# A change to a kernel

A Trainium2 kernel in raw Bass. Each change is traced through the code before it is run; then its result is given, and at the end why.

## The inputs

The reference program's inputs, by name, type and shape:

~~~text
x: float32 [8, 256, 256]
ctx_2048: float32 [8, 77, 512]
mask_BxS2_ik0: int32 [8, 77]
mask_BxS2_if0: int32 [8, 77]
L0_xattn_b: float32 [1]
L0_ffn_gate_w: float32 [256, 8]
L0_ffn_Wg: float32 [8, 256, 704]
L0_ffn_Wu: float32 [8, 256, 704]
L0_ffn_Wd: float32 [8, 704, 256]
L0_ffn_Sg: float32 [256, 352]
L0_ffn_Su: float32 [256, 352]
L0_ffn_Sd: float32 [352, 256]
L1_xattn_W_in: float32 [256, 256]
L1_xattn_b_in: float32 [256]
L1_xattn_g_res: float32 [256]
L1_xattn_g_init: float32 [512]
L1_ffn_gate_w: float32 [32, 256]
L1_ffn_e_bias: float32 [32]
L1_ffn_up_w: float32 [32, 128, 256]
L1_ffn_down_w: float32 [32, 256, 128]
L1_ffn_shared_up_w: float32 [512, 256]
L1_ffn_shared_down_w: float32 [256, 512]
~~~

## The kernel

This version passes the check below. Parts that the changes do not touch are left out, as marked.

~~~python
from contextlib import ExitStack
import numpy as np
import concourse.bass as bass
from concourse import mybir
F32 = mybir.dt.float32
BF16 = mybir.dt.bfloat16
I32 = mybir.dt.int32
U32 = mybir.dt.uint32
ALU = mybir.AluOpType
ACT = mybir.ActivationFunctionType
AX = mybir.AxisListType
P = 128
B, S, D = 8, 256, 256
NT = B * S // P
NG = NT // 4
GB = (0, 4, 8, 12, NT)
# ... lines 17 to 19 left out
E0, I0, IS0 = 8, 704, 352
IR = 64
E1 = 32
NBLK = NT * 2 + E0 - 1
WE = 4 * I0 + 6 * D
WSH = 4 * IS0 + 3 * D
SC = 4
TOPK = 6
RW = 300
RW0, TRASH0 = D + 4, NBLK * P + P
RK, RC, RT6 = D, D + 8, D + 40
# ... lines 31 to 37 stand in the diff
RSQ_SCALE = 64.0 / 9.0
CI = 0
CL = CI + P
CT = CL + 77
CT2 = CT + 77
CIO = CT2 + 512
CTC = CIO + NBLK
CJ = CTC + 2
CTR = CJ + 1
CIM = CTR + P
CLO = CIM + 16
CT6 = CLO + 64
CT0 = CT6 + NT
CWR = CT0 + NT
NC_ = CWR + 32
# ... lines 53 to 106 left out
class Lane:
    def __init__(self, e, signals):
        self.e, self.s, self.dry = e, signals, isinstance(e, Dry)
        self.count, self.met, self.order, self.copy, self.last = {}, {}, {}, None, None
    def up(self, name, key, by):
# ... lines 112 to 117 left out
        self.last = (name, *key)
        self.s.at[self.copy, name, key] = n
        return self.s.sem(home), by
    def mark(self, name, *key):
        return self.up(name, key, 1)
    def land(self, name, *key):
        return self.up(name, key, 16)
    def wait_ge(self, name, *key):
        if any(isinstance(k, int) and k < 0 for k in key):
            return
        value = self.s.at.get((self.copy, name, key), self.s.at.get((None, name, key)))
        if value is None:
            if not self.dry:
                raise KeyError((self.copy, name, key))
            return
        home = SHARED.get(name, name)
        if self.met.get(home, 0) < value:
            self.met[home] = value
            self.e.wait_ge(self.s.sem(home), value)
# ... lines 137 to 158 left out
def bc(ap, n):
    return ap.unsqueeze(len(ap.shape)).broadcast_to([*ap.shape, n])
# ... lines 161 to 171 left out
BLOCKS = (35, 36, 37, 38, NBLK)
SPLIT = EARLY + BLOCKS[0] - 3
# ... lines 174 to 176 left out
GROUP = {i: g for g in range(NR) for i in range(GB[g], GB[g + 1])}
ROWS = {n: [] for n in range(NT + 7)}
for i_ in range(NT):
    ROWS[9 + i_ if i_ < 8 else (16, 17, 17, 18)[i_ - 8] if i_ < 12 else 13 + i_ // 2].append(i_)
ROUTED = {}
# ... lines 182 to 225 left out
def build(nc, x, ctxt, vb, mask, plT, b0, gate0, w0, w0s, winT, b_in, g_res, g_init, gate1, e_bias, w1, consts, out):
# ... lines 227 to 235 left out
    with ExitStack() as st:
        def alloc(st, name, shape, dt=F32):
            return st.enter_context(nc.sbuf_tensor(name, shape, dt))
# ... lines 239 to 241 left out
        X = sb("X", [P, NT, D])
        CC = sb("CC", [P, NC_])
# ... lines 244 to 259 left out
        XT = sb("XT", [P, 2, 2, P])
# ... lines 261 to 263 left out
        PR = sb("PR", [P, 2, NT])
        SLOT = sb("SLOT", [P, 2, NT], U32)
        TAB = sb("TAB", [1, NBLK + 1], I32)
        PB = st.enter_context(nc.psum_tensor("PB", [P, 8, 512], F32))
        ident = CC[:, CI:CI + P]
        WS = sb("WS", [P, WSH])
        WK = sb("WK", [P, 5152])
# ... lines 271 to 275 left out
        ROOM = MEM[:, 23808:36904]
        CX = ROOM[0:KV, 0:4096].rearrange("k (b d) -> k b d", b=B)
        A = ROOM[:, 4096:8320]
        XNA = ROOM[:, 8320:12480].rearrange("p (t d) -> p t d", t=NT)
# ... lines 280 to 305 left out
        LG0 = WK[:, 0:128].rearrange("p (t e) -> p t e", t=NT)
        m8 = WK[:, 128:256].rearrange("p (t e) -> p t e", t=NT)
        i8 = WK[:, 256:384].bitcast(U32).rearrange("p (t e) -> p t e", t=NT)
        if_ = WK[:, 384:512].rearrange("p (t e) -> p t e", t=NT)
        A1 = WK[:, 1280:1408].rearrange("p (t e) -> p t e", t=NT)
        A2 = WK[:, 1408:1536].rearrange("p (t e) -> p t e", t=NT)
        MM = WK[:, 1536:1600].bitcast(BF16).rearrange("p (t e) -> p t e", t=NT)
        TT = WK[:, 1600:1728].rearrange("p (t e) -> p t e", t=NT)
# ... lines 314 to 316 left out
        SF = WK[:, 1752:1784].rearrange("p (k t) -> p k t", k=2)
        T1 = WK[:, 1784:1912]
        T2 = A[0:1, 256:256 + NBLK * 32].rearrange("p (i e) -> p i e", e=32)
        LOWER = WK[:, 1912:2168].rearrange("p (g e f) -> p g e f", g=4, e=8)
        PAGE_I, PAGE_S = (WK[:, a:a + 32].bitcast(I32) for a in (2316, 2348))
        PAGE_U = WK[:, 2380:2420]
        PAGE_G = WK[:, 2452:2460]
        PAGE_N, PAGE_L, PAGE_B, PAGE_V, PAGE_O, PAGE_Z, PAGE_F, PAGE_D, PAGE_E = (
            WK[:, a:a + 32].rearrange("p (g e) -> p g e", g=4)
            for a in (2420, 2460, 2492, 2524, 2556, 2588, 2620, 2652, 2684))
        PAGE_T = WK[:, 2716:2724]
        TF = WK[0:1, 2224:2224 + NBLK + 1]
        XS = WK[:, 1536:1536 + 3 * RW0].rearrange("p (a d) -> p a d", a=3)
        SGB = WK[:, 512:512 + 768]
        HB = WK[:, 3020:3020 + 1536].rearrange("p (a c) -> p a c", a=2)
        XLATE = WK[:, 4556:5068].rearrange("p (a d) -> p a d", a=2)
# ... lines 333 to 338 left out
        XR = MEM[:, 27904:27904 + NT * RW].rearrange("p (t c) -> p t c", t=NT)
        GY = MEM[:, 32704:34752].rearrange("p (a k d) -> p a k d", a=4, k=2)
        XQ = MEM[:, 34752:35776].rearrange("p (a d) -> p a d", a=4)
# ... lines 342 to 367 left out
        SCAN = MB1[:, 1424:1568].rearrange("p (a c) -> p a c", a=3)
        EV = MB1[:, 832 + 8:840 + 8]
        PAGES = EV[0:1, 5:6].bitcast(I32)
        Y6 = [MEM[:, a + 1536 * k:a + 1536 * k + 1536] for a, m in ((23808, 5), (0, 6)) for k in range(m)]
        def iota(n, m=NT):
            return CC[:, CIO:CIO + n].unsqueeze(1).broadcast_to([P, m, n])
# ... lines 374 to 380 stand in the diff
            return (packed[b // 4] >> (5 * (b % 4))) & (E1 - 1)
        def ctx_of(b):
            return "in_ctx1" if b > 1 else "in_ctx0"
        def pe_program(q):
            e = q.e
            def job_row(u):
# ... lines 387 to 389 left out
                for b in range(4):
                    t = e.matmul(PB[:, 7, b * KV:(b + 1) * KV], PLB[:, 4 * u + b, :], CC[0:KV, CT:CT + KV],
# ... lines 392 to 404 left out
            def job_dp(k):
# ... lines 406 to 408 left out
                q.wait_ge("dpa", k - 1)
                e.matmul(PB[0:KV, 7, :], CC[0:KV, CL:CL + KV], HP[:, k % 2, :, :].rearrange("k b d -> k (b d)"),
                         start=True, stop=True).then_inc(*q.mark("dp", k))
            jobs = {0: [(job_row, 0)], 1: [(job_row, 1)], 6: [(job_cnt, 0)], 7: [(job_cnt, 1)], 8: [(job_cnt, 2)],
                    10: [(job_cnt, 3)], 13: [(job_dp, 0)], 14: [(job_dp, 1)], 15: [(job_dp, 2)], 16: [(job_dp, 3)]}
            def queries(i, routed):
# ... lines 415 to 417 left out
                q.wait_ge("xtr", routed[1])
# ... lines 419 to 421 left out
                if i % 2 == 0:
# ... lines 423 to 425 left out
                    q.wait_ge("xtr", routed[0])
# ... lines 427 to 430 left out
            def scores(i):
                q.wait_ge("xt", i)
                q.wait_ge("kb", i // 2)
                q.wait_ge("s1", i - 1)
                for c in range(2):
                    t = e.matmul(PB[:, 2 + c, 0:4 * KV], XT[:, i % 2, c, :],
                                 KB[:, i // 2 % 2, c, :, :].rearrange("p h k -> p (h k)"), start=True, stop=True)
                t.then_inc(*q.mark("scores", i))
            def turn_probs(i):
                q.wait_ge("ex", i)
                q.wait_ge("pt", i - 1)
                q.wait_ge("set", "pad")
                for c in range(5):
                    t = e.transpose(PB[:, 4 + c // 4, (c % 4) * P:(c % 4 + 1) * P], SSW[:, i % 2, c * P:(c + 1) * P], ident)
                t.then_inc(*q.mark("tp", i))
            def values(i):
                q.wait_ge("pt", i)
                q.wait_ge(f"in_v{min(i // 4, 1)}")
                q.wait_ge("o1", i - 1)
                for c in range(5):
                    t = e.matmul(PB[:, 6, HEADS[c][0] * 33:(HEADS[c][-1] + 1) * 33], PT[:, c * P:(c + 1) * P],
                                 VB[:, i // 2, VCOL[c]:VCOL[c + 1]], start=(c == 0), stop=(c == 4), skip_group_check=True)
                t.then_inc(*q.mark("pv", i))
            def router_turn(i, n):
                k = i % 2
                q.wait_ge("xnb", i)
                q.wait_ge(*(("xt", min(n, NT - 1)) if k else ("kb", min(n, NT - 1) // 2)))
                q.wait_ge("xtr", i - 2)
                for c in range(2):
                    t = e.transpose(PB[:, k, 256 + c * P:256 + (c + 1) * P], XNA[:, i, c * P:(c + 1) * P], ident)
                t.then_inc(*q.mark("rt", i))
            def router(i, n):
                q.wait_ge("xtr", i)
                q.wait_ge("in_sm", 3)
                q.wait_ge("o1", min(n - 4, NT - 1))
                if n > NT + 4:
                    q.wait_ge("lgc", 0)
                for c in range(2):
# ... lines 469 to 491 stand in the diff
                    q.wait_ge(*busy[k])
            def turn_x(n, nb):
                kind, i = item(n, nb)
                src = XS[:, i % 3, :] if kind == "b" else XNA[:, i, :] if i < EARLY else XLATE[:, i % 2, :]
                if kind == "b":
                    q.wait_ge(f"xs{i % 3}", i)
# ... lines 498 to 508 stand in the diff
                    if i == 0:
                        q.wait_ge("in_dw", 1)
                    q.wait_ge("tab")
                    regs[i] = e.value_load(TAB[0:1, i:i + 1], min_val=0, max_val=E0 - 1)
                    o = up_out(n)
                    for m in range(2):
                        q.wait_ge("xtb", n)
                        q.wait_ge(f"uw{m}{i % (3 - m)}", i)
                        q.wait_ge("h", n - 2)
                        for c in range(7 - 3 * m):
                            to = (c + 8 * m) * P
                            for k in range(2):
                                t = e.matmul(o[:, to:to + P], UPW[m][i % (3 - m)][:, k, c * P:(c + 1) * P],
                                             XT[:, n % 2, k, :], start=(k == 0), stop=(k == 1))
                        t.then_inc(*q.mark(f"up{m}", n))
# ... lines 524 to 540 stand in the diff
                for g, k in steps_of(n, nb):
                    if not late and k in (1, 2, 3, 4) and n + 1 < EARLY + nb + LATE:
                        q.wait_ge("xtb", n + 1)
# ... lines 544 to 546 left out
            def down(n, nb):
                kind, i = item(n, nb)
                base, nch = 4 * IS0, 6 if kind == "b" else 3
                q.wait_ge("h", n)
                q.wait_ge("y", n - 1)
                idle(7)
                for j in range(nch):
                    m = IS0 - 2 * P if kind == "s" and j == 2 else P
                    w = (DW[:, bass.ds(regs[i], 1), j * D:(j + 1) * D].rearrange("p e c -> p (e c)") if kind == "b"
                         else WS[:, base + j * D:base + (j + 1) * D])
                    t = e.matmul(PB[:, 7, 0:D], HB[0:m, n % 2, j * P:(j + 1) * P], w[0:m, :],
                                 start=(j == 0), stop=(j == nch - 1))
                t.then_inc(*q.mark("dn", n))
            def mid(g, name, b6=2, b7=3):
# ... lines 561 to 571 left out
                if name == "wi":
                    q.wait_ge("win", 1)
                    q.wait_ge("dpa", 3)
# ... lines 575 to 606 left out
                if name == "rank":
# ... lines 608 to 613 left out
                    for i in range(4):
                        t = e.matmul(PB[:, b7, (i + 1) * 32:160], ONB[:],
                                     smb[:, i, :].unsqueeze(1).broadcast_to([P, 4 - i, 32]), start=False,
# ... lines 617 to 619 left out
                if name == "pages":
                    q.wait_ge("d2")
                    q.wait_ge("set1", "ones")
                    idle(3)
                    e.matmul(PB[:, 3, 0:P], ONF, D2, start=True, stop=True).then_inc(*q.mark("pages"))
            def block_iteration(n, nb):
                if n + 1 < EARLY + nb + LATE:
# ... lines 627 to 634 stand in the diff
            e.matmul(PB[:, 5, 0:128], TRB[:], MM.rearrange("p t e -> p (t e)"), start=True, stop=False,
                     skip_group_check=True)
            for i in range(NT):
                if i + 1 < NT:
                    e.matmul(PB[:, 5, (i + 1) * 8:128], ONB[:], MM[:, i, :].unsqueeze(1).broadcast_to([P, NT - 1 - i, 8]),
                             start=False, stop=False, skip_group_check=True)
                t = e.matmul(PB[:, 5, 128 + 8 * (i // 4):160], ONB[:],
# ... lines 642 to 651 stand in the diff
                c, g = UNITS[n]
                lo, hi = GB[g] * P, GB[g + 1] * P
                q.wait_ge("in_w1s")
# ... lines 655 to 657 left out
                for k in range(2):
                    t = e.matmul(PB[:, n % 2, 0:hi - lo], W1S[:, c, k * P:(k + 1) * P], XTA[:, k, lo:hi],
# ... lines 660 to 729 left out
            def end1(c):
# ... lines 731 to 733 left out
                for i in range(8, NT, 2):
# ... lines 735 to 743 left out
                    e.matmul(o, ident, X[:, i, :], start=False, stop=True).then_inc(*q.mark("sum", i))
            q.copies(number1, [2 * n for n in PAIRS], end1)
        def act_program(q):
# ... lines 747 to 752 left out
            def normed(i):
                q.wait_ge("norm1", (0, 1, 3, 3)[i // 4])
                q.wait_ge("tq", i - 2)
                e.activation(XN[:, i % 2, :], X[:, i, :], ACT.Identity, bias=BX[:, i:i + 1],
                             scale=R2[:, i:i + 1]).then_inc(*q.mark("xn", i))
            def turned_queries(i):
                q.wait_ge("tq", i)
                q.wait_ge("scores", i - 2)
                e.activation(XT[:, i % 2, :, :].rearrange("p c t -> p (c t)"), PB[:, 1, 0:D], ACT.Copy).then_inc(
                    *q.mark("xt", i))
                if i % 2 == 0:
# ... lines 764 to 766 left out
                    q.wait_ge("scores", 2 * b - 3)
# ... lines 768 to 772 left out
            def turned_probs(i):
                q.wait_ge("tp", i)
                q.wait_ge("pv", i - 1)
                e.activation(PT, PB[:, 4:6, :].rearrange("p u c -> p (u c)")[:, 0:5 * P], ACT.Copy).then_inc(
                    *q.mark("pt", i))
            def turned_rows(i):
                q.wait_ge("rt", i)
                q.wait_ge("lg", i - 2)
                e.activation(XTR[:, i % 2, :, :].rearrange("p c t -> p (c t)"), PB[:, i % 2, 256:512],
                             ACT.Copy).then_inc(*q.mark("xtr", i))
            def router_rows(i):
                q.wait_ge("norm2", i // 4)
                e.activation(XNA[:, i, 0:D], X[:, i, :], ACT.Identity, bias=BX[:, i:i + 1],
                             scale=RS[:, i:i + 1]).then_inc(*q.mark("xnb", i))
            def exponentials(i):
                q.wait_ge("s2", i)
                s = SS[:, i % 2, :, :]
                e.activation(s, s, ACT.Exp).then_inc(*q.mark("ex", i))
            def patches(k):
# ... lines 792 to 817 stand in the diff
                q.wait_ge("up0", n)
                q.wait_ge("h", n - 1)
                if kind == "b":
                    o = up_out(n)
                    e.activation(SGB[:, 0:5 * P], o[:, 0:5 * P], ACT.Silu)
                    e.activation(SGB[P - IR:P, 5 * P:6 * P], o[0:IR, 5 * P:6 * P], ACT.Silu).then_inc(*q.mark("sg", n))
                else:
                    bg, w = shared_banks(n, nb)[0], IS0 - 2 * P
                    e.activation(SGB[:, 0:2 * P], PB[:, bg, 0:2 * P], ACT.Silu)
                    e.activation(SGB[0:w, 2 * P:3 * P], PB[0:w, bg, 2 * P:3 * P], ACT.Silu).then_inc(*q.mark("sg", n))
            def mid(g, name, b6=2, b7=3):
                a = GB[g]
                if name in ("q1", "q2"):
                    to = XQ if name == "q1" else XR[:, a:a + 4, 0:D]
# ... lines 832 to 838 left out
                if name == "t1":
                    for h, b in ((0, b6), (1, b7)):
                        q.wait_ge("t1", g, h)
                        q.wait_ge("wi", g - 1, h)
                        e.activation(XP[h].rearrange("p j c t -> p (j c t)"), PB[:, b, :], ACT.Copy).then_inc(
# ... lines 844 to 857 left out
            def block_iteration(n, nb):
                count = EARLY + nb + LATE
                if n + 1 < count:
                    turned_x(n + 1)
                if n < count:
                    banks = (4, 5) if n >= EARLY + nb else (6, 7)
# ... lines 864 to 867 left out
                    gates(n, nb)
                    for g, name in steps:
                        if name in ("t1", "t2"):
# ... lines 871 to 880 stand in the diff
            def up1(n):
                c, g = UNITS[n]
                w = (GB[g + 1] - GB[g]) * P
# ... lines 884 to 888 left out
            def end0(c):
                nb = BLOCKS[c]
                last, count = EARLY + nb - 1, EARLY + nb + LATE
                for n in range(SPLIT, count):
# ... lines 893 to 900 left out
            def step(s, n_pairs):
# ... lines 902 to 911 left out
                if s + 1 < n_pairs:
                    q.wait_ge("bt", s + 1)
                    q.wait_ge("bu", s - 2)
                    e.activation(XTB[:, (s + 1) % 3, :, :, :].rearrange("p a k t -> p (a k t)"), PB[:, (s + 1) % 2, :],
                                 ACT.Copy).then_inc(*q.mark("bxt", s + 1))
# ... lines 917 to 923 left out
            def end1(c):
# ... lines 925 to 927 left out
                for i in range(8, NT, 2):
                    q.wait_ge("sum", i)
                    e.activation(X[:, i, :], PB[:, i // 2, 0:D], ACT.Copy).then_inc(*q.mark("end", i))
# ... lines 931 to 934 left out
        def dve_program(q):
# ... lines 936 to 975 left out
            def stats(i, name, *after):
                k = len(means) % 4
                q.wait_ge(*after)
                if len(means) > 3:
                    q.wait_ge(*means[-4])
                e.bn_stats(BNS[:, k, :], X[:, i, :]).then_inc(*q.mark(name + "_raw"))
                q.wait_ge(*q.last)
                e.bn_aggr(MV[:, i, :], BNS[:, k, :]).then_inc(*q.mark(name, i))
                means.append(q.last)
            behind = []
# ... lines 986 to 989 left out
            def finish():
                while behind:
                    tick()
            def norm_steps(g, after, first, n=1):
# ... lines 994 to 1085 left out
            jobs = {0: [(job_row, 0), (first_norm, 1)], 1: [(job_row, 1)], 2: [(job_neg,)], 3: [(job_mark, 0)],
# ... lines 1087 to 1090 left out
            def scores(i, all_):
                s = SS[:, i % 2, :, :]
                b = i // 2
                q.wait_ge("scores", i)
                q.wait_ge(*masked)
                q.wait_ge("tp", i - 2)
                e.tensor_tensor(s.rearrange("p (u h) k -> p u h k", u=2),
                                PB[:, 2:4, 0:4 * KV].rearrange("p u (h k) -> p u h k", h=4),
                                MB[:, b * KV:(b + 1) * KV].unsqueeze(1).unsqueeze(1).broadcast_to([P, 2, 4, KV]),
                                ALU.add).then_inc(*q.mark("s1", i))
# ... lines 1101 to 1103 left out
                q.wait_ge("s1", i)
                q.wait_ge("s2", i - 1)
                e.tensor_reduce(M8[:], s, AX.X, ALU.max).then_inc(*q.mark("mx", i))
            def values(i):
                po = PB[:, 6, 0:NH * 33].rearrange("p (h d) -> p h d", h=NH)
                q.wait_ge("pv", i)
                e.reciprocal(RD[:], po[:, :, DH]).then_inc(*q.mark("att_v"))
                q.wait_ge(*q.last)
                q.wait_ge("o2", i - 1)
                e.tensor_tensor(OT, po[:, :, 0:DH], RD[:].unsqueeze(2).broadcast_to([P, NH, DH]), ALU.mult).then_inc(
                    *q.mark("o1", i))
            def logits(k, lo, hi):
                q.wait_ge("lg", hi - 1)
                e.tensor_copy(LG0[:, lo:hi, :], PB[:, 6, 264 + 8 * lo:264 + 8 * hi].rearrange("p (t e) -> p t e", e=8)
                              ).then_inc(*q.mark("lgc", k))
            first_norm(0)
            finish()
            q.wait_ge("in_mask")
            e.tensor_scalar(MB, MI, -1.0, 1.0, ALU.mult, ALU.add).then_inc(*q.mark("att_v"))
            q.wait_ge(*q.last)
            q.wait_ge("in_b0")
            e.tensor_scalar(MB, MB, -1e30, B0[:, 0:1], ALU.mult, ALU.add).then_inc(*q.mark("att_v"))
# ... lines 1126 to 1234 stand in the diff
                                PAGE_E[0:1, :, :].rearrange("p g e -> p (g e)").unsqueeze(1).broadcast_to([1, NBLK, 32]),
                                ALU.is_ge).then_inc(*q.mark("l0_v"))
                q.wait_ge(*q.last)
                e.tensor_tensor(T2, T2, CC[0:1, CWR:CWR + 32].unsqueeze(1).broadcast_to([1, NBLK, 32]), ALU.mult).then_inc(
                    *q.mark("l0_v"))
                q.wait_ge(*q.last)
                e.tensor_reduce(TF[:, 0:NBLK], T2, AX.X, ALU.add)
                e.tensor_copy(TF[:, NBLK:NBLK + 1], PAGE_G[0:1, 4:5]).then_inc(*q.mark("l0_v"))
                q.wait_ge(*q.last)
                e.tensor_copy(TAB[:], TF).then_inc(*q.mark("tab"))
            scale = {}
            def late_rows(n, nb):
                kind, i = item(n, nb)
                if kind == "s" and i >= EARLY:
# ... lines 1249 to 1252 left out
            def target(n, nb):
                kind, i = item(n, nb)
                if kind == "b":
                    xs = XS[:, i % 3, :]
                    q.wait_ge(f"xs{i % 3}", i)
                    e.tensor_scalar(DT[:, i % 4, 0:1], xs[:, D:D + 1], float(-i * P), CC[:, CJ:CJ + 1], ALU.add,
                                    ALU.not_equal).then_inc(*q.mark("l0_v"))
                    q.wait_ge(*q.last)
                    e.tensor_scalar(DT[:, i % 4, 2:3], xs[:, D + 3:D + 4], DT[:, i % 4, 0:1], xs[:, D + 2:D + 3], ALU.mult,
                                    ALU.add).then_inc(*q.mark("l0_v"))
                    scale[n] = q.last
                    e.tensor_scalar(DT[:, i % 4, 1:2], CC[:, CJ:CJ + 1], float(i * P), xs[:, D + 1:D + 2], ALU.add,
                                    ALU.max).then_inc(*q.mark("l0_v"))
# ... lines 1266 to 1268 left out
            def hidden(n, nb):
# ... lines 1270 to 1288 left out
            def result(n, nb):
                kind, i = item(n, nb)
                q.wait_ge("dn", n)
                if kind == "s":
                    done = q.mark("done0") if n == EARLY + nb + LATE - 1 else q.mark("y", n)
                    e.tensor_tensor(X[:, i, :], X[:, i, :], PB[:, 7, 0:D], ALU.add).then_inc(*done)
                else:
                    q.wait_ge(f"ys{i % 2}", i - 2)
                    q.wait_ge(*scale[n])
                    e.tensor_scalar(YS[:, i % 2, :], PB[:, 7, 0:D], DT[:, i % 4, 2:3], None, ALU.mult).then_inc(
                        *q.mark("y", n))
            def block_iteration(n, nb):
                count = EARLY + nb + LATE
                if EARLY + nb <= n + 2 < count:
                    late_rows(n + 2, nb)
                if n + 1 < count:
                    target(n + 1, nb)
                if n < count:
                    if item(n, nb) == ("b", 12):
                        route_init()
# ... lines 1309 to 1314 stand in the diff
                    *q.mark(*name))
            def norm2(g, name, scale, shift, *off):
                a, b = GB[g], GB[g + 1]
# ... lines 1318 to 1321 left out
            def mid(g, name, b6=2, b7=3):
                a, b = GB[g], GB[g + 1]
                if name == "sum":
                    for i in range(4):
                        q.wait_ge(f"ga{i}", a + i)
                    if g < 3:
                        q.wait_ge("y", EARLY - 1)
                    else:
                        q.wait_ge("done0")
                    for j in range(2):
                        done = q.mark("gy", g) if j else q.mark("mid_v")
                        e.tensor_tensor(X[:, a:b, :], X[:, a:b, :], GY[:, :, j, :], ALU.add).then_inc(*done)
# ... lines 1334 to 1432 left out
            def slots(g, b7):
                a, b = GB[g], GB[g + 1]
                loc, tot = PB[:, b7, 0:128].rearrange("p (t e) -> p t e", t=4), PB[:, b7, 128:160]
                n_new, upto = SCAN[:, 0, 16:48], SCAN[:, 1, 16:48]
# ... lines 1437 to 1448 left out
                e.tensor_tensor(wide, bc(OVER, 4), CC[:, CIM:CIM + 4].unsqueeze(1).broadcast_to([P, E1, 4]),
                                ALU.is_gt).then_inc(*q.mark("mid_v"))
                q.wait_ge(*q.last)
                e.tensor_reduce(n_new, wide, AX.X, ALU.add).then_inc(*q.mark("mid_v"))
# ... lines 1453 to 1458 left out
                e.tensor_tensor(NEW, upto, n_new, ALU.subtract).then_inc(*q.mark("mid_v"))
                q.wait_ge(*q.last)
                e.tensor_scalar(NEW, NEW, float(P), EV[:, 0:1], ALU.mult, ALU.add).then_inc(*q.mark("mid_v"))
                q.wait_ge(*q.last)
                e.tensor_tensor(DELTA, NEW, DELTA, ALU.subtract).then_inc(*q.mark("mid_v"))
# ... lines 1464 to 1475 left out
            def pages_left(g):
                n_new, upto = SCAN[:, 0, 16:48], SCAN[:, 1, 16:48]
# ... lines 1478 to 1485 left out
                e.tensor_scalar(T32, upto, EV[:, 1:2], CC[:, CJ:CJ + 1], ALU.add, ALU.is_le).then_inc(*q.mark("mid_v"))
                q.wait_ge(*q.last)
                e.tensor_reduce(EV[:, 2:3], T32, AX.X, ALU.add).then_inc(*q.mark("mid_v"))
                q.wait_ge(*q.last)
                e.scalar_tensor_tensor(EV[:, 3:4], EV[:, 2:3], float(E1), EV[:, 2:3], ALU.is_lt, ALU.mult).then_inc(
# ... lines 1491 to 1494 left out
                e.scalar_tensor_tensor(EV[:, 0:1], upto[:, 31:32], float(P), EV[:, 0:1], ALU.mult, ALU.add)
                e.tensor_tensor(EV[:, 1:2], EV[:, 1:2], upto[:, 31:32], ALU.add).then_inc(*q.mark("base", g))
            def left(n, nb):
# ... lines 1498 to 1510 stand in the diff
                mid(g, name)
                if name == "left":
                    pages_left(g)
# ... lines 1514 to 1517 left out
            def number_pages():
                q.wait_ge("base", NR - 1)
                e.tensor_scalar(D2, ident, EV[:, 4:5], None, ALU.mult).then_inc(*q.mark("d2"))
            def page_experts():
# ... lines 1522 to 1525 left out
                e.scalar_tensor_tensor(pack, e4[:, :, 3], float(E1), e4[:, :, 2], ALU.mult, ALU.add).then_inc(*q.mark("l1_v"))
                for j in (1, 0):
                    q.wait_ge(*q.last)
                    e.scalar_tensor_tensor(pack, pack, float(E1), e4[:, :, j], ALU.mult, ALU.add).then_inc(*q.mark("l1_v"))
# ... lines 1530 to 1713 left out
        def sp_program(q):
# ... lines 1715 to 1751 left out
            def up_weights(i, m, nb):
                if i < nb:
# ... lines 1754 to 1757 left out
                    lo, hi = ((0, 7 * P), (7 * P, 11 * P))[m]
# ... lines 1759 to 1824 left out
            def fetch6(i, pairs):
# ... lines 1826 to 1830 left out
                upto = 6 * GB[GROUP[i] + 1] + 31
                upto = upto if upto < 112 else 2 * pairs - 1
# ... lines 1833 to 1915 left out
    for c, h, to, a, m in SPANS:
# ... lines 1917 to 1920 left out
def kernel(**inputs):
# ... lines 1922 to 1938 left out
    for name, a in given.items():
        a = np.ascontiguousarray(a)
        arrays[f"in_{name}"] = a
        args.append(nc.dram_tensor(f"in_{name}", a.shape, _mybir.dt.from_np(a.dtype), kind="ExternalInput").ap())
    args.append(nc.dram_tensor("out_x", (B, S, D), _mybir.dt.float32, kind="ExternalOutput").ap())
# ... lines 1944 to 1946 left out
~~~

## The check

Each version is built for the chip and then run in the instruction-level simulator with its race detector on. The run must end, and the outputs must be finite and agree with the reference within bounds. A version can fail by a data race, a semaphore race, a deadlock, NaN or inf, wrong values, a read of memory that it has not written, or a refusal by the build. The simulator fills memory that was never written with NaN and refuses most reads of bytes that still belong to an earlier tile.

## Change 1, to the kernel above

~~~diff
--- before.py
+++ after.py
@@ -31,7 +31,7 @@
 NB1 = (B * S * TOPK + E1 * (P - 1)) // P
 TRASH = P * P + P
 LOW = -3.0e38
-EARLY = 14
+EARLY, FILL = 14, 3
 LATE = NT - EARLY
 EPS = 1e-5
 RSQ_MAGIC = 1597463007.0
@@ -374,7 +374,9 @@
         def up_out(n):
             return PB[:, 3 * (n % 2):3 * (n % 2) + 3, :].rearrange("p b c -> p (b c)")
         def shared_banks(n, nb):
-            return (0, 2) if n >= EARLY + nb else (3 * (n % 2), 3 * (n % 2) + 1)
+            return (5, 2) if n == 0 else (0, 2) if n >= EARLY + nb else (3 * (n % 2), 3 * (n % 2) + 1)
+        def turn_place(n):
+            return PB[:, 7, D:2 * D] if n < 2 else PB[:, 5, 0:D] if n < FILL else PB[:, 6, 0:D]
         def four_experts(q, k):
             return q.e.value_load(TABE[0:1, k:k + 1], min_val=0, max_val=E1 ** 4 - 1)
         def expert(packed, b):
@@ -469,23 +471,6 @@
                     t = e.matmul(PB[:, 6, 264 + i * 8:264 + (i + 1) * 8], XTR[:, i % 2, c, :], G0[:, c, :],
                                  start=(c == 0), stop=(c == 1))
                 t.then_inc(*q.mark("lg", i))
-            routed = [-1, -1]
-            for n in range(NT + 7):
-                if 0 <= n - 1 < NT:
-                    scores(n - 1)
-                if n < NT:
-                    queries(n, routed)
-                for i in ROUTED.get(n, ()):
-                    router(i, n)
-                if 0 <= n - 3 < NT:
-                    values(n - 3)
-                if 0 <= n - 2 < NT:
-                    turn_probs(n - 2)
-                for i in ROWS.get(n - 1, ()):
-                    router_turn(i, n)
-                    routed[i % 2] = i
-                for f, k in jobs.get(n, ()):
-                    f(k)
             regs, busy = {}, {}
             def idle(k):
                 if k in busy:
@@ -498,11 +483,30 @@
                 elif i >= EARLY:
                     q.wait_ge("xl", i)
                 q.wait_ge("xtb", n - 1)
-                q.wait_ge("lgc", 1)
-                idle(6)
+                if n < FILL:
+                    q.wait_ge("dpa", 3)
+                    q.wait_ge("h", n - 2)
+                else:
+                    q.wait_ge("lgc", 1)
+                    idle(6)
+                to = turn_place(n)
                 for c in range(2):
-                    t = e.transpose(PB[:, 6, c * P:(c + 1) * P], src[:, c * P:(c + 1) * P], ident)
+                    t = e.transpose(to[:, c * P:(c + 1) * P], src[:, c * P:(c + 1) * P], ident)
                 t.then_inc(*q.mark("tx", n))
+            def shared_up(n, m, nb=NBLK):
+                q.wait_ge("xtb", n)
+                q.wait_ge("in_ws")
+                if n < FILL:
+                    q.wait_ge("s1", NT - 1)
+                    q.wait_ge("pt", NT - 1)
+                b = shared_banks(n, nb)[m]
+                for c in range(3):
+                    w = min(P, IS0 - c * P)
+                    for k in range(2):
+                        a = (2 * m + k) * IS0 + c * P
+                        t = e.matmul(PB[0:w, b, c * P:(c + 1) * P], WS[:, a:a + w], XT[:, n % 2, k, :],
+                                     start=(k == 0), stop=(k == 1))
+                t.then_inc(*q.mark(f"up{m}", n))
             def up(n, nb):
                 kind, i = item(n, nb)
                 if kind == "b":
@@ -524,17 +528,9 @@
                         if m == 0:
                             between(n, nb)
                 else:
-                    q.wait_ge("xtb", n)
-                    q.wait_ge("in_ws")
                     q.wait_ge("h", n - 1 if n >= EARLY + nb else n - 2)
-                    for m, b in enumerate(shared_banks(n, nb)):
-                        for c in range(3):
-                            w = min(P, IS0 - c * P)
-                            for k in range(2):
-                                a = (2 * m + k) * IS0 + c * P
-                                t = e.matmul(PB[0:w, b, c * P:(c + 1) * P], WS[:, a:a + w], XT[:, n % 2, k, :],
-                                             start=(k == 0), stop=(k == 1))
-                        t.then_inc(*q.mark(f"up{m}", n))
+                    for m in range(2):
+                        shared_up(n, m, nb)
                     between(n, nb)
             def between(n, nb):
                 late = n >= EARLY + nb
@@ -627,8 +623,39 @@
                     turn_x(n + 1, nb)
                 if n < EARLY + nb + LATE:
                     up(n, nb)
-            q.wait_ge("lgc", 1)
-            turn_x(0, NBLK)
+            routed = [-1, -1]
+            for n in range(NT + 7):
+                if 0 <= n - 1 < NT:
+                    scores(n - 1)
+                if n < NT:
+                    queries(n, routed)
+                if n == NT + 2:
+                    shared_up(0, 0)
+                for i in ROUTED.get(n, ()):
+                    router(i, n)
+                if 0 <= n - 3 < NT:
+                    values(n - 3)
+                if 0 <= n - 2 < NT:
+                    turn_probs(n - 2)
+                if n == NT + 2:
+                    shared_up(0, 1)
+                if n == NT + 4:
+                    shared_up(1, 1)
+                for i in ROWS.get(n - 1, ()):
+                    router_turn(i, n)
+                    routed[i % 2] = i
+                if n in (NT + 1, NT + 2):
+                    turn_x(n - NT - 1, NBLK)
+                if n == NT + 3:
+                    shared_up(1, 0)
+                if n == NT + 4:
+                    down(0, NBLK)
+                for f, k in jobs.get(n, ()):
+                    f(k)
+            turn_x(2, NBLK)
+            down(1, NBLK)
+            shared_up(2, 0)
+            q.wait_ge("h", 0)
             q.wait_ge("mm")
             q.wait_ge("trb")
             q.wait_ge("set", "onb")
@@ -642,10 +669,11 @@
                              MM[:, i, :].unsqueeze(1).broadcast_to([P, 4 - i // 4, 8]), start=False, stop=(i == NT - 1),
                              skip_group_check=True)
             t.then_inc(*q.mark("rank0"))
-            for n in range(SPLIT):
+            shared_up(2, 1)
+            turn_x(FILL, NBLK)
+            for n in range(FILL, SPLIT):
                 block_iteration(n, NBLK)
-                if n >= 1:
-                    down(n - 1, NBLK)
+                down(n - 1, NBLK)
             q.wait_ge("tab")
             number = e.value_load(TAB[0:1, NBLK:NBLK + 1], min_val=0, max_val=P)
             def up1(n):
@@ -792,26 +820,11 @@
                 q.wait_ge("dp", k)
                 e.activation(DPA[0:KV, 2 * k:2 * k + 2, :].rearrange("k b d -> k (b d)"), PB[0:KV, 7, :],
                              ACT.Copy).then_inc(*q.mark("dpa", k))
-            normed(0)
-            for n in range(NT + 7):
-                if n < NT:
-                    turned_queries(n)
-                if 0 <= n - 2 < NT:
-                    turned_probs(n - 2)
-                for i in ROWS.get(n - 1, ()):
-                    turned_rows(i)
-                if n + 1 < NT:
-                    normed(n + 1)
-                if 0 <= n - 1 < NT:
-                    exponentials(n - 1)
-                if 13 <= n < 17:
-                    patches(n - 13)
-                for i in ROWS.get(n, ()):
-                    router_rows(i)
             def turned_x(n):
                 q.wait_ge("tx", n)
+                q.wait_ge("scores", NT - 1)
                 q.wait_ge("up1", n - 2)
-                e.activation(XT[:, n % 2, :, :].rearrange("p c t -> p (c t)"), PB[:, 6, 0:D], ACT.Copy).then_inc(
+                e.activation(XT[:, n % 2, :, :].rearrange("p c t -> p (c t)"), turn_place(n), ACT.Copy).then_inc(
                     *q.mark("xtb", n))
             def gates(n, nb):
                 kind, i = item(n, nb)
@@ -871,10 +884,33 @@
                             mid(g, name, *banks)
                         if name in ("sum", "wi"):
                             mid(g, "q1" if name == "sum" else "q2")
-            turned_x(0)
+            normed(0)
+            for n in range(NT + 7):
+                if n < NT:
+                    turned_queries(n)
+                if 0 <= n - 2 < NT:
+                    turned_probs(n - 2)
+                for i in ROWS.get(n - 1, ()):
+                    turned_rows(i)
+                if n in (NT + 3, NT + 5):
+                    gates((n - NT - 3) // 2, NBLK)
+                if n == NT + 6:
+                    turned_x(2)
+                if n + 1 < NT:
+                    normed(n + 1)
+                if 0 <= n - 1 < NT:
+                    exponentials(n - 1)
+                if 13 <= n < 17:
+                    patches(n - 13)
+                for i in ROWS.get(n, ()):
+                    router_rows(i)
+                if n in (NT + 1, NT + 2):
+                    turned_x(n - NT - 1)
             q.wait_ge("pr0")
             e.activation(PR[:, 1, :], PR[:, 0, :], ACT.Exp).then_inc(*q.mark("pre"))
-            for n in range(SPLIT):
+            gates(2, NBLK)
+            turned_x(FILL)
+            for n in range(FILL, SPLIT):
                 block_iteration(n, NBLK)
             q.wait_ge("tab")
             number = e.value_load(TAB[0:1, NBLK:NBLK + 1], min_val=0, max_val=P)
@@ -1126,109 +1162,6 @@
             masked = q.last
             q.wait_ge("in_cc")
             e.tensor_copy(TRB[:], CC[:, CTR:CTR + P]).then_inc(*q.mark("trb"))
-            for n in range(NT + 7):
-                if 0 <= n - 1 < NT:
-                    scores(n - 1, n % 4 == 3 and n + 1 < NT or n % 4 == 1 and n > 8 or n == 16)
-                if 0 <= n - 4 < NT:
-                    stats(n - 4, "st", "o2", n - 4)
-                if 0 <= n - 3 < NT:
-                    values(n - 3)
-                for f, *k in jobs.get(n, ()):
-                    f(*k)
-                if n % 4 == 3 and 4 <= n < NT + 4:
-                    behind.append(norm_steps(n // 4 - 1, ("st", n - 4), False))
-                    if n > NT:
-                        finish()
-                if n == NT + 4:
-                    logits(0, 0, NT - 4)
-            for k, (lo, hi) in enumerate(((0, NT - 4), (NT - 4, NT))):
-                if k:
-                    logits(1, lo, hi)
-                q.wait_ge("lgc", k)
-                for i in range(lo, hi):
-                    t = e.max(m8[:, i, :], LG0[:, i, :])
-                t.then_inc(*q.mark("l0_v"))
-                q.wait_ge(*q.last)
-                for i in range(lo, hi):
-                    t = e.max_index(i8[:, i, :], m8[:, i, :], LG0[:, i, :])
-                t.then_inc(*q.mark("l0_v"))
-            q.wait_ge(*q.last)
-            e.tensor_copy(if_, i8).then_inc(*q.mark("l0_v"))
-            q.wait_ge(*q.last)
-            e.tensor_tensor(A1, iota(8), bc(if_[:, :, 0], 8), ALU.is_equal)
-            e.tensor_tensor(A2, iota(8), bc(if_[:, :, 1], 8), ALU.is_equal).then_inc(*q.mark("l0_v"))
-            q.wait_ge(*q.last)
-            e.tensor_tensor(MM, A1, A2, ALU.add).then_inc(*q.mark("mm"))
-            e.tensor_tensor(PR[:, 0, :], m8[:, :, 1], m8[:, :, 0], ALU.subtract).then_inc(*q.mark("pr0"))
-            q.wait_ge("pre")
-            e.tensor_scalar(PR[:, 0, :], PR[:, 1, :], 1.0, None, ALU.add).then_inc(*q.mark("l0_v"))
-            q.wait_ge(*q.last)
-            e.reciprocal(XNA[:, :, D + 2], PR[:, 0, :]).then_inc(*q.mark("l0_v"))
-            q.wait_ge(*q.last)
-            e.scalar_tensor_tensor(XNA[:, :, D + 3], PR[:, 1, :], -1.0, XNA[:, :, D + 2], ALU.add, ALU.mult).then_inc(
-                *q.mark("l0_v"))
-            PRE = PB[:, 5, 0:128].rearrange("p (t e) -> p t e", t=NT)
-            upto, before = PAGE_U[:, 8:40].rearrange("p (g e) -> p g e", g=4), PAGE_U[:, 0:32].rearrange(
-                "p (g e) -> p g e", g=4)
-            ge = T1.rearrange("p (g t e) -> p g t e", g=4, t=4)
-            def tiles(v):
-                return v.unsqueeze(2).broadcast_to([P, 4, 4, 8])
-            for v in (PAGE_U[:, 0:8], PAGE_G[:, 0:1], PAGE_F[:, 0, :]):
-                t = e.memset(v, 0.0)
-            t.then_inc(*q.mark("l0_v"))
-            q.wait_ge("rank0")
-            e.tensor_scalar(PAGE_I, PB[:, 5, 128:160], float(P - 1), None, ALU.add).then_inc(*q.mark("l0_v"))
-            q.wait_ge(*q.last)
-            e.tensor_scalar(PAGE_S, PAGE_I, 7, None, ALU.logical_shift_right).then_inc(*q.mark("l0_v"))
-            q.wait_ge(*q.last)
-            e.tensor_copy(PAGE_U[:, 8:40], PAGE_S).then_inc(*q.mark("l0_v"))
-            q.wait_ge(*q.last)
-            e.tensor_tensor(PAGE_N, upto, before, ALU.subtract).then_inc(*q.mark("l0_v"))
-            t = q.last
-            e.tensor_reduce(PAGE_G[:, 1:5], upto, AX.X, ALU.add)
-            e.tensor_scalar(PAGE_V, before, float(P), None, ALU.mult).then_inc(*q.mark("l0_v"))
-            q.wait_ge(*t)
-            e.tensor_tensor(LOWER, PAGE_N.unsqueeze(2).broadcast_to([P, 4, 8, 8]),
-                            CC[:, CLO:CLO + 64].rearrange("p (e f) -> p e f", e=8).unsqueeze(1).broadcast_to([P, 4, 8, 8]),
-                            ALU.mult).then_inc(*q.mark("l0_v"))
-            t = q.last
-            e.tensor_scalar(PAGE_Z, PAGE_N, 0.0, None, ALU.is_gt)
-            q.wait_ge(*t)
-            e.tensor_reduce(PAGE_L, LOWER, AX.X, ALU.add).then_inc(*q.mark("l0_v"))
-            q.wait_ge(*q.last)
-            e.tensor_tensor(PAGE_B, PAGE_L, bc(PAGE_G[:, 0:4], 8), ALU.add).then_inc(*q.mark("l0_v"))
-            q.wait_ge(*q.last)
-            e.scalar_tensor_tensor(PAGE_O, PAGE_B, float(P), PAGE_V, ALU.mult, ALU.subtract).then_inc(*q.mark("l0_v"))
-            t = q.last
-            e.tensor_tensor(PAGE_E, PAGE_B, PAGE_N, ALU.add)
-            q.wait_ge(*t)
-            e.tensor_copy(PAGE_F[:, 1, :], PAGE_O[:, 0, :]).then_inc(*q.mark("l0_v"))
-            for g in (1, 2):
-                q.wait_ge(*q.last)
-                e.tensor_tensor(PAGE_T, PAGE_O[:, g, :], PAGE_F[:, g, :], ALU.subtract).then_inc(*q.mark("l0_v"))
-                q.wait_ge(*q.last)
-                e.tensor_tensor(PAGE_T, PAGE_T, PAGE_Z[:, g, :], ALU.mult).then_inc(*q.mark("l0_v"))
-                q.wait_ge(*q.last)
-                e.tensor_tensor(PAGE_F[:, g + 1, :], PAGE_F[:, g, :], PAGE_T, ALU.add).then_inc(*q.mark("l0_v"))
-            q.wait_ge(*q.last)
-            e.tensor_tensor(PAGE_D, PAGE_O, PAGE_F, ALU.subtract)
-            pre = PRE.rearrange("p (g t) e -> p g t e", g=4)
-            tt0 = TT.rearrange("p (g t) e -> p g t e", g=4)
-            e.tensor_tensor(ge, pre, tiles(PAGE_V), ALU.is_ge).then_inc(*q.mark("l0_v"))
-            q.wait_ge(*q.last)
-            e.tensor_tensor(ge, ge, tiles(PAGE_D), ALU.mult)
-            e.tensor_tensor(tt0, pre, tiles(PAGE_F), ALU.add).then_inc(*q.mark("l0_v"))
-            q.wait_ge(*q.last)
-            e.tensor_tensor(tt0, tt0, ge, ALU.add).then_inc(*q.mark("l0_v"))
-            for k, a in enumerate((A1, A2)):
-                q.wait_ge(*q.last)
-                e.tensor_tensor(a, a, TT, ALU.mult).then_inc(*q.mark("l0_v"))
-                q.wait_ge(*q.last)
-                e.tensor_reduce(SF[:, k, :], a, AX.X, ALU.add).then_inc(*q.mark("l0_v"))
-            q.wait_ge(*q.last)
-            e.tensor_copy(XNA[:, :, D], SF[:, 0, :])
-            e.tensor_copy(XNA[:, :, D + 1], CC[:, CT0:CT0 + NT])
-            e.tensor_copy(SLOT[:], SF).then_inc(*q.mark("slot0"))
             def expert_table():
                 q.wait_ge("zeroed")
                 e.tensor_tensor(T2, CC[0:1, CIO:CIO + NBLK].unsqueeze(2).broadcast_to([1, NBLK, 32]),
@@ -1309,6 +1242,117 @@
                     for g, k in steps_of(n, nb):
                         mid(g, NAMES[k], *((4, 5) if n >= EARLY + nb else (6, 7)))
                     hidden(n, nb)
+            for n in range(NT + 7):
+                if 0 <= n - 1 < NT:
+                    scores(n - 1, n % 4 == 3 and n + 1 < NT or n % 4 == 1 and n > 8 or n == 16)
+                if 0 <= n - 4 < NT:
+                    stats(n - 4, "st", "o2", n - 4)
+                if 0 <= n - 3 < NT:
+                    values(n - 3)
+                for f, *k in jobs.get(n, ()):
+                    f(*k)
+                if n % 4 == 3 and 4 <= n < NT + 4:
+                    behind.append(norm_steps(n // 4 - 1, ("st", n - 4), False))
+                    if n > NT:
+                        finish()
+                        hidden(0, NBLK)
+                if n == NT + 4:
+                    logits(0, 0, NT - 4)
+            for k, (lo, hi) in enumerate(((0, NT - 4), (NT - 4, NT))):
+                if k:
+                    logits(1, lo, hi)
+                q.wait_ge("lgc", k)
+                for i in range(lo, hi):
+                    t = e.max(m8[:, i, :], LG0[:, i, :])
+                t.then_inc(*q.mark("l0_v"))
+                t = q.last
+                if k == 0:
+                    hidden(1, NBLK)
+                q.wait_ge(*t)
+                for i in range(lo, hi):
+                    t = e.max_index(i8[:, i, :], m8[:, i, :], LG0[:, i, :])
+                t.then_inc(*q.mark("l0_v"))
+                if k == 0:
+                    result(0, NBLK)
+            q.wait_ge(*q.last)
+            e.tensor_copy(if_, i8).then_inc(*q.mark("l0_v"))
+            q.wait_ge(*q.last)
+            e.tensor_tensor(A1, iota(8), bc(if_[:, :, 0], 8), ALU.is_equal)
+            e.tensor_tensor(A2, iota(8), bc(if_[:, :, 1], 8), ALU.is_equal).then_inc(*q.mark("l0_v"))
+            q.wait_ge(*q.last)
+            e.tensor_tensor(MM, A1, A2, ALU.add).then_inc(*q.mark("mm"))
+            e.tensor_tensor(PR[:, 0, :], m8[:, :, 1], m8[:, :, 0], ALU.subtract).then_inc(*q.mark("pr0"))
+            result(1, NBLK)
+            PRE = PB[:, 5, 0:128].rearrange("p (t e) -> p t e", t=NT)
+            upto, before = PAGE_U[:, 8:40].rearrange("p (g e) -> p g e", g=4), PAGE_U[:, 0:32].rearrange(
+                "p (g e) -> p g e", g=4)
+            ge = T1.rearrange("p (g t e) -> p g t e", g=4, t=4)
+            def tiles(v):
+                return v.unsqueeze(2).broadcast_to([P, 4, 4, 8])
+            for v in (PAGE_U[:, 0:8], PAGE_G[:, 0:1], PAGE_F[:, 0, :]):
+                t = e.memset(v, 0.0)
+            t.then_inc(*q.mark("l0_v"))
+            q.wait_ge("rank0")
+            e.tensor_scalar(PAGE_I, PB[:, 5, 128:160], float(P - 1), None, ALU.add).then_inc(*q.mark("l0_v"))
+            q.wait_ge(*q.last)
+            e.tensor_scalar(PAGE_S, PAGE_I, 7, None, ALU.logical_shift_right).then_inc(*q.mark("l0_v"))
+            q.wait_ge(*q.last)
+            e.tensor_copy(PAGE_U[:, 8:40], PAGE_S).then_inc(*q.mark("l0_v"))
+            q.wait_ge(*q.last)
+            e.tensor_tensor(PAGE_N, upto, before, ALU.subtract).then_inc(*q.mark("l0_v"))
+            t = q.last
+            e.tensor_reduce(PAGE_G[:, 1:5], upto, AX.X, ALU.add)
+            e.tensor_scalar(PAGE_V, before, float(P), None, ALU.mult).then_inc(*q.mark("l0_v"))
+            q.wait_ge(*t)
+            e.tensor_tensor(LOWER, PAGE_N.unsqueeze(2).broadcast_to([P, 4, 8, 8]),
+                            CC[:, CLO:CLO + 64].rearrange("p (e f) -> p e f", e=8).unsqueeze(1).broadcast_to([P, 4, 8, 8]),
+                            ALU.mult).then_inc(*q.mark("l0_v"))
+            t = q.last
+            e.tensor_scalar(PAGE_Z, PAGE_N, 0.0, None, ALU.is_gt)
+            q.wait_ge(*t)
+            e.tensor_reduce(PAGE_L, LOWER, AX.X, ALU.add).then_inc(*q.mark("l0_v"))
+            q.wait_ge(*q.last)
+            e.tensor_tensor(PAGE_B, PAGE_L, bc(PAGE_G[:, 0:4], 8), ALU.add).then_inc(*q.mark("l0_v"))
+            q.wait_ge(*q.last)
+            e.scalar_tensor_tensor(PAGE_O, PAGE_B, float(P), PAGE_V, ALU.mult, ALU.subtract).then_inc(*q.mark("l0_v"))
+            t = q.last
+            e.tensor_tensor(PAGE_E, PAGE_B, PAGE_N, ALU.add)
+            q.wait_ge(*t)
+            e.tensor_copy(PAGE_F[:, 1, :], PAGE_O[:, 0, :]).then_inc(*q.mark("l0_v"))
+            for g in (1, 2):
+                q.wait_ge(*q.last)
+                e.tensor_tensor(PAGE_T, PAGE_O[:, g, :], PAGE_F[:, g, :], ALU.subtract).then_inc(*q.mark("l0_v"))
+                q.wait_ge(*q.last)
+                e.tensor_tensor(PAGE_T, PAGE_T, PAGE_Z[:, g, :], ALU.mult).then_inc(*q.mark("l0_v"))
+                q.wait_ge(*q.last)
+                e.tensor_tensor(PAGE_F[:, g + 1, :], PAGE_F[:, g, :], PAGE_T, ALU.add).then_inc(*q.mark("l0_v"))
+            q.wait_ge(*q.last)
+            e.tensor_tensor(PAGE_D, PAGE_O, PAGE_F, ALU.subtract)
+            pre = PRE.rearrange("p (g t) e -> p g t e", g=4)
+            tt0 = TT.rearrange("p (g t) e -> p g t e", g=4)
+            e.tensor_tensor(ge, pre, tiles(PAGE_V), ALU.is_ge).then_inc(*q.mark("l0_v"))
+            q.wait_ge(*q.last)
+            e.tensor_tensor(ge, ge, tiles(PAGE_D), ALU.mult)
+            e.tensor_tensor(tt0, pre, tiles(PAGE_F), ALU.add).then_inc(*q.mark("l0_v"))
+            q.wait_ge(*q.last)
+            e.tensor_tensor(tt0, tt0, ge, ALU.add).then_inc(*q.mark("l0_v"))
+            for k, a in enumerate((A1, A2)):
+                q.wait_ge(*q.last)
+                e.tensor_tensor(a, a, TT, ALU.mult).then_inc(*q.mark("l0_v"))
+                q.wait_ge(*q.last)
+                e.tensor_reduce(SF[:, k, :], a, AX.X, ALU.add).then_inc(*q.mark("l0_v"))
+            placed = q.last
+            q.wait_ge("pre")
+            e.tensor_scalar(PR[:, 0, :], PR[:, 1, :], 1.0, None, ALU.add).then_inc(*q.mark("l0_v"))
+            q.wait_ge(*q.last)
+            e.reciprocal(XNA[:, :, D + 2], PR[:, 0, :]).then_inc(*q.mark("l0_v"))
+            q.wait_ge(*q.last)
+            e.scalar_tensor_tensor(XNA[:, :, D + 3], PR[:, 1, :], -1.0, XNA[:, :, D + 2], ALU.add, ALU.mult).then_inc(
+                *q.mark("l0_v"))
+            q.wait_ge(*placed)
+            e.tensor_copy(XNA[:, :, D], SF[:, 0, :])
+            e.tensor_copy(XNA[:, :, D + 1], CC[:, CT0:CT0 + NT])
+            e.tensor_copy(SLOT[:], SF).then_inc(*q.mark("slot0"))
             def offset(a, b, *name):
                 q.wait_ge(*q.last)
                 e.scalar_tensor_tensor(R2[:, a:b], MV[:, a:b, 0], -1.0, RS[:, a:b], ALU.mult, ALU.mult).then_inc(
@@ -1498,13 +1542,12 @@
                 for g, k in steps_of(n, nb):
                     if k == 5:
                         pages_left(g)
-            for n in range(SPLIT):
+            hidden(2, NBLK)
+            expert_table()
+            for n in range(FILL, SPLIT):
                 block_iteration(n, NBLK)
-                if n >= 1:
-                    result(n - 1, NBLK)
+                result(n - 1, NBLK)
                 left(n, NBLK)
-                if n == 0:
-                    expert_table()
             q.wait_ge("tab")
             number = e.value_load(TAB[0:1, NBLK:NBLK + 1], min_val=0, max_val=P)
             def behind_blocks(g, name):
~~~

### Trace

1. The diff in order.
 - `FILL = 3` is added.
 - `shared_banks(0)` becomes (5, 2). `turn_place` gives bank 7 cols 256:512 for n=0,1, bank 5 cols 0:256 for n=2, and bank 6 after that.
 - PE: the attention loop moves below the block helpers. `turn_x` gets new waits and `shared_up` is split out of `up`. `turn_x(0..1)`, `shared_up(0..1)` and `down(0)` enter iterations 17 to 20. `turn_x(2)`, `down(1)`, `shared_up(2,*)` and `turn_x(3)` stand around rank0. Blocks start at 3.
 - ACT: `turned_x` waits for `scores` 15. `turned_x(0..1)` run at 17, 18, `gates(0..1)` at 19, 21, `turned_x(2)` at 22, and `gates(2)` comes after `pre`.
 - DVE: the loop and routing move below `block_iteration`. `hidden(0)`, `hidden(1)`, `result(0)`, `result(1)` and `hidden(2)` are interleaved. The `pre` chain goes near the end, and `expert_table` before block 3.

2. Are the helpers defined before use? On PE, `regs, busy = {}, {}`, `turn_x`, `shared_up` and `down` precede the moved loop. On ACT, `turned_x` and `gates` precede it. On DVE, `scale = {}`, `hidden` and `result` precede it. The body of `hidden` is left out, so its bank lookup is not visible; `gates` does use `shared_banks(n, nb)[0]`, giving 5 for n=0.

3. Bank 7, n=0. `job_dp(3)` at iteration 16 writes bank 7 and ACT copies it as `dpa` 3. `turn_x(0)` at 17 waits `q.wait_ge("dpa", 3)`, so no reader of that copy remains. `turn_x(1)` waits for `xtb` 0, the ACT read of turn 0. `down(0)` at 20 writes bank 7 cols 0:256, but `shared_up(1, 0)` at 19 already waited for `xtb` 1. `down(1)` waits for `y` 0, the DVE read. Bank 7 is handed over each time.

4. XT slots. `turned_x(0)` overwrites XT[:,0], last read by `scores(14)`. `turned_x(1)` overwrites XT[:,1], read by `scores(15)`. The line `q.wait_ge("scores", NT - 1)` orders both. `turned_x(2)` waits for `up1` 0 and `turned_x(3)` for `up1` 1. PE marks `up1` 0 at 18 and 1 at 20, so counts rise in key order. `up0` is marked 0 at 18, 1 at 19, 2 after the loop, also rising.

5. Bank 5. `turn_probs(15)` at 17 puts chunk 4 in bank 5, and ACT reads it as `pt` 15. `shared_up(0, 0)` at 18 waits `q.wait_ge("pt", NT - 1)`. Then `turn_x(2)` overwrites the gate output with a wait for `h` 0, which follows `sg` 0 through `hidden(0)`, as its name and the old `up` waits imply. Then rank0 writes 0:160. Can ACT still be reading turn 2? `shared_up(2, 0)` precedes rank0 and waits for `xtb` 2. The first rank0 matmul has `start=True`, which clears the bank's written-bits by the Trainium skill's PSUM page, so cols 128:160 begin by overwriting despite the old data. Next writer of bank 5: blocks 3 to 13 use (3,4) or (0,1). Block 15 uses 3 to 5, and DVE reached `h` long after reading PRE.

6. Banks 2, 3, 4. `shared_up(0,1)` writes 2, `shared_up(1,0)` writes 3, `shared_up(1,1)` writes 4. Earlier readers are DVE `s1` 15 and ACT `pt` 15, both waited in `if n < FILL`. Block 3 reuses (3,4) after `h` 1.

7. Banks 0, 1 for n=2. `router_turn(14)` and `(15)` fill cols 256:512 at 21, read by `turned_rows`. `shared_up(2, 0)` reaches col 351 and names no `xtr` wait of its own. Is the read done? `router(i, n)` begins with `q.wait_ge("xtr", i)`, and all routers run on PE inside the loop. The contents of ROUTED are left out, but `logits(1, ...)` needs `lg` 15, and `lg` is marked only in `router`. So `xtr` 15 is met before. Block 4 reuses (0,1) after `h` 2.

8. Bank 6. `turn_x(3)` waits for `lgc` 1, the last logits copy; routers already waited for `o1` 15 (min(n-4, 15) from n=19). Removing `lgc` from turns 0 to 2 is harmless, since none of them uses bank 6.

9. Deadlock walk, all lanes.
 - PE 17: `turn_x(0)`. ACT 17: `turned_probs(15)` (needs `pv` 14, PE 17), then `turned_x(0)`. PE 18: `shared_up(0,0)`, `values(15)`, `shared_up(0,1)`, router turn, `turn_x(1)`. ACT 18: `turned_x(1)`.
 - PE 19: `router_turn(11)` needs `xnb` 11 (ACT 18), then `shared_up(1,0)`. ACT 19: `turned_rows(11)`, `gates(0)`, then `router_rows(12)`, which needs `norm2` 3. DVE 19 calls `finish()` before `hidden(0)`, so `norm2` 3 does not sit behind the SiLU. `tick()`, which `finish()` calls, is left out.
 - PE 20: `shared_up(1,1)`, turns 12 and 13, `down(0)` on `h` 0. DVE 20: `logits(0)` needs `lg` 11, not `down`.
 - PE 21 and later routers need `lgc` 0, met at DVE 20. ACT 21: `turned_rows(14,15)`, `gates(1)` with `up0` 1 and `h` 0. DVE then does `hidden(1)`, `result(0)` (dn 0 from PE 20), `logits(1)`.
 - ACT 22: `turned_x(2)` needs `tx` 2. PE after the loop: `turn_x(2)` on `h` 0, `down(1)` on `h` 1 and `y` 0, `shared_up(2,0)`, `mm`. DVE: `mm`, `pr0`, `result(1)` on `dn` 1, then `rank0`. No waiter depends on something behind itself.

10. The tail. PE: rank0, `shared_up(2,1)`, `turn_x(3)`. ACT: `pre`, `gates(2)` on `up0` 2 and `h` 1, `turned_x(3)`. DVE: routing, `hidden(2)` on `sg` 2 and `up1` 2, then `expert_table`. Block 3 on PE does `turn_x(4)` (xtb 3), `up(3)`, `down(2)` on `h` 2 and `y` 1; `result(2)` follows. Every tile 0 to 13 gets exactly one up, gate, hidden, down and result.

11. SGB and HB. SGB is one buffer: `gates(1)` waits for `h` 0 and `gates(2)` for `h` 1. HB has two slots, and `hidden(2)` reuses slot 0, read by `down(0)`. DVE consumed `dn` 0 in `result(0)`. These are WK cols 512:1280 and 3020:4556, and WK names printed for routing (0:512, 1280:2724) do not cross them. Whether an attention buffer lies there is in left-out lines.

12. X[:, 0, :] is updated by `result(0)` earlier. Its ACT reader `router_rows(0)` marked `xnb` 0, which PE waited for before `dn` 0. Stats for tile 0 are on DVE itself, which waits for the `bn_stats` mark before `bn_aggr`. XNA 0 to 2 are read after `xnb`, likewise through `router_turn`.

13. The moved `pre` chain. PR[:, 0] is overwritten after `q.wait_ge("pre")`, so the ACT read is done. The reciprocal and its successor wait on `q.last`. `placed` keeps the SF mark, an older count already met. XNA col D+3 is written by a marked instruction before the `slot0` mark on the same in-order engine. In the max loop, `t = q.last` is saved before `hidden(1)`, so `max_index` waits for the right mark. The k=0 `max_index` count is below k=1's and is covered.

14. `in_ws` now gates PE at 18. The SP issue order is left out, so whether that load stands behind an attention-end wait cannot be settled. WS is its own allocation, with no reason printed for such a wait.

15. Weighing: no printed line gives a race or a cycle. The riskiest new access is `shared_up(2, 0)` over the router turns in bank 0, closed by `q.wait_ge("xtr", i)` in `router`. Next is rank0 over turn 2 in bank 5, closed by `xtb` 2. Remaining doubt is aliasing of HB or SGB with attention buffers, and the SP order. The forecast is a pass, with a race as the likeliest alternative.

Verdict before the run: it passes the check (chance of passing: 73 in 100).

### Result

The version passed the check. It also gave the right result on a Trainium2 chip.

## Why change 1 passed

A near version failed with a data race:

~~~text
PsumBankConflict: PSUM bank conflict (core 0): Activation READ(PB) and the earlier PE WRITE(PB) both use PSUM bank 7, partitions 0-31, and nothing orders them: the earlier instruction is PE instruction #368 and engine Activation is only synchronized with PE instructions through #365.
Prior Instruction I-581 :  PE Matmult out=[dt.float32@PB_set+3584:[[4096, 128], [1, 256]]] in=[dt.float32@WS_set+1920:[[2176, 96], [1, 256]], dt.float32@WK_set+4044:[[5152, 96], [1, 128]]] start_tensor_calc=False stop_tensor_calc=True tile_size=(128, 128) tile_position=(0, 0)  update:S[s_dn]++1
[cut]
~~~

From that version to this one:

~~~diff
--- before.py
+++ after.py
@@ -377,5 +377,5 @@
             return (5, 2) if n == 0 else (0, 2) if n >= EARLY + nb else (3 * (n % 2), 3 * (n % 2) + 1)
         def turn_place(n):
-            return PB[:, 7, D:2 * D] if n < FILL else PB[:, 6, 0:D]
+            return PB[:, 7, D:2 * D] if n < 2 else PB[:, 5, 0:D] if n < FILL else PB[:, 6, 0:D]
         def four_experts(q, k):
             return q.e.value_load(TABE[0:1, k:k + 1], min_val=0, max_val=E1 ** 4 - 1)
@@ -486,5 +486,5 @@
                 if n < FILL:
                     q.wait_ge("dpa", 3)
-                    q.wait_ge("y", n - 2)
+                    q.wait_ge("h", n - 2)
                 else:
                     q.wait_ge("lgc", 1)
~~~

The easiest place to break is PSUM around `turn_x(2, NBLK)`, which is followed directly by `down(1, NBLK)`. `down` writes `PB[:, 7, 0:D]` and waits for `h` 1 and `y` 0, but not for `xtb` 2. ACT's read of turn 2 is therefore unordered with those matmuls.

The passing version keeps the two apart by bank: `PB[:, 5, 0:D] if n < FILL` puts turn 2 in bank 5. Only turns 0 and 1 stay in bank 7, and `shared_up(1, 0)` has waited for `xtb` 1 before `down(0)`.

The near version put turn 2 in `PB[:, 7, D:2 * D]`. The message's writer is `down(1)`: it writes at byte 3584*4 of PB, which is bank 7, and its HB operand starts at 3020 + 768 + 256 = 4044. It is PE #368. ACT is synchronized only through #365, which fits two transposes followed by three `down` matmuls. The ACT reader is likely `turned_x(2)`. The columns are disjoint, yet the checker goes by bank, and the Trainium skill's PSUM page says that different columns of one bank and quadrant still collide.

Bank 5 holds the gate output of tile 0, so the wait became `q.wait_ge("h", n - 2)`. `shared_up(2, 0)` then waits for `xtb` 2 before rank0 rewrites bank 5.

The trace in hindsight. The forecast was right. Step 5 carries most of it: turn 2 in bank 5 after `h` 0, read before rank0 through `xtb` 2. Step 3 closes bank 7 for turns 0 and 1, but no step sets `down(1)` against ACT's read of turn 2, the pair that failed in the near version, and step 15 ranks other accesses as riskiest. Step 7 is false in "reaches col 351": the chunks end at column 3 * 128 = 384, so the last is 383; 96 is the partition count of the third chunk. The overlap with 256:512 and its closure by `xtr` stand. Steps 2, 5, 7, 9, 10, 11 and 14 leaned in part on left-out lines (`hidden`, ROUTED, `tick`, buffer aliases, SP order). The pass settles these doubts for the checked build and inputs.

To carry over. When a matmul stage is moved next to a transpose whose result another engine reads, check that every later PE write to that PSUM bank and quadrant is ordered after that read, or put it in another PSUM bank; disjoint columns of one bank and quadrant do not separate them.
